# A change to a kernel

A Trainium2 kernel in raw Bass. Each change is traced through the code before it is run; then its result is given, and at the end why.

## The inputs

From the reference program:

~~~python
kernel_name = 'mk_flamingo_gated_d1_seqx_r4_9ecc74'
~~~

The reference program's inputs, by name, type and shape:

~~~text
x: float32 [16, 128, 512]
ctx_2048: float32 [16, 128, 512]
g_xattn: float32 [1]
g_ffn: float32 [1]
L0_xattn_Wq: float32 [128, 128]
L0_xattn_bq: float32 [128]
L0_xattn_Wk: float32 [128, 128]
L0_xattn_bk: float32 [128]
L0_xattn_Wv: float32 [128, 128]
L0_xattn_bv: float32 [128]
L0_xattn_Wo: float32 [128, 128]
L0_xattn_bo: float32 [128]
L0_ffn_gate_up_packed: int32 [2816, 64]
L0_ffn_gate_up_scales: float16 [4, 2816]
L0_ffn_down_packed: int32 [512, 176]
L0_ffn_down_scales: float16 [11, 512]
~~~

## The kernel

This version passes the check below. Parts that the changes do not touch are left out, as marked.

~~~python
from contextlib import ExitStack
import numpy as np
import concourse.bass as bass
from concourse import mybir
ALU = mybir.AluOpType
ACT = mybir.ActivationFunctionType
AXIS_X = mybir.AxisListType.X
F32 = mybir.dt.float32
F32R = mybir.dt.float32r
BF16 = mybir.dt.bfloat16
F16 = mybir.dt.float16
FP8E3 = mybir.dt.float8e3
U32 = mybir.dt.uint32
P = 128
B = 16
T = 512
HEADS = 8
KC = P // HEADS
ROT = KC // 2
KT = T // P
INNER = 1408
IT = INNER // P
GU = 2 * INNER // P
LN_EPS = 1e-5
RMS_EPS = 1e-6
SCORE_SCALE = KC ** -0.5
STACK = 64
PARTS = 3
MAX_ROW = P - 1
OFF = -200.0
QUAD = 4
GROUP = 4
GU_WORDS, DN_WORDS = GU * T // 8, KT * INNER // 8
WORDS = GU_WORDS + DN_WORDS
PIECES = (slice(0, GU_WORDS // 2), slice(GU_WORDS // 2, GU_WORDS), slice(GU_WORDS, WORDS))
UNITS = 4
RING = 3
TILES = HEADS * KT
PER_SLOT = TILES // (UNITS * QUAD)
HALF_LOADS = 10
SPLIT_STORES = 2
def score_tiles(unit, slot):
    ahead, n = (2, 0) if unit == UNITS - 1 else (1, unit + 1)
    first = (n * QUAD + slot) * PER_SLOT
    return ahead, list(range(first, first + PER_SLOT))
def bank_before(at, n):
    return at - (RING if n >= RING else TILES - max(m for m in range(TILES) if m % RING == n) + n)
def turn_of(b, p):
    return b // 2 if isinstance(b, int) else (b - p) // 2
def attend(nc, d, keep):
    with ExitStack() as ctx:
        sb = lambda name, shape, dt: ctx.enter_context(nc.sbuf_tensor(name, shape, dt))
        ps = lambda name, shape, dt: ctx.enter_context(nc.psum_tensor(name, shape, dt))
        sem = lambda name: ctx.enter_context(nc.semaphore(name))
        two = range(2)
# ... lines 56 to 66 left out
        stats = [sb(f"stats{p}", [P, 6], F32) for p in two]
        moments = [sb(f"moments{p}", [P, 2], F32) for p in two]
        rstd = [sb(f"rstd{p}", [P, 2], F32) for p in two]
        proj = [sb(f"proj{p}", [P, 2, T], F32) for p in two]
        swap = [sb(f"swap{p}", [P, T], F32) for p in two]
        split = [sb(f"split{p}", [P, 2, 2, T], F32R) for p in two]
        q_stack = [sb(f"q_stack{p}", [P, HEADS, T], F32R) for p in two]
        k_stack = [sb(f"k_stack{p}", [P, HEADS // 2, T], F32R) for p in two]
        v_ones = [sb(f"v_ones{p}", [P, KT, HEADS, 2 * KC], F32) for p in two]
        x_res = [sb(f"x_res{p}", [P, T], F32) for p in two]
        probs = [sb(f"probs{p}", [P, QUAD, 2, T], F32) for p in two]
        row_max = [sb(f"row_max{p}", [P, HEADS, KT], F32) for p in two]
        neg_max = [sb(f"neg_max{p}", [HEADS * KT, P], F32R) for p in two]
        sums_of = sb("pv_sb", [P, T], F32)
        scale_of = sb("scale_of", [P, T], F32)
        heads_out = sb("heads_out", [P, T], F32)
        quad_out1 = sb("quad_out1", [P, T], F32)
        other_rows = sb("other_rows", [P, 2], F32)
        attn = sb("attn", [P, T], F32)
        wo = sb("wo", [P, P], F32)
        bias_o, gate_bias = sb("bias_o", [P, 1], F32), sb("gate_bias", [P, 1], F32)
        gate_in = sb("gate_in", [P, 2], F32)
# ... lines 89 to 98 left out
        misc_ps = ps("misc_ps", [P, T], F32)
# ... lines 100 to 126 left out
        heads = sem("heads1")
        rests = sem("rests1")
        stored = [sem(f"stored{p}") for p in two]
        v_ready = sem("v_ready")
        half_in = [[sem(f"half_in{p}{h}") for h in two] for p in two]
        x_in = [sem(f"x_in{p}") for p in two]
        scored = sem("scored")
        maxed = sem("maxed")
        max_turned = sem("max_turned")
        max_neg = sem("max_neg")
        max_in = [sem(f"max_in{p}") for p in two]
        st_done = sem("st_done")
        expd = sem("expd")
        pv_done = sem("pv_done")
        pv_out = sem("pv_out")
        passed = sem("passed")
        sums_up = sem("sums_up")
        logs = sem("logs")
        inverses = sem("inverses")
        quad_up = sem("quad_up")
        quad_done = sem("quad_done")
        mixed = sem("mixed")
        attn_ok = sem("attn_ok")
        x_ok = sem("x_ok")
        x_stored = [sem(f"x_stored{p}") for p in two]
        v_cols = [slice(q * KC, (q + 1) * KC) for q in two]
        spread = [[(1 - q) * KC + i % KC for i in range(2 * KC)] for q in two]
        partner = [(i // ROT) * ROT + (i + ROT // 2) % ROT for i in range(32)]
        WEIGHTS, CONSTS, BLANKS = 16 * 3, 16 * 8, 4
        CONSTS_BIAS, CONSTS_ONES, CONSTS_ALL = 5, 7, 8
        half = IT // 2
        parts_of_values = [(vals, rows, part_of, piece, odd) for odd in two for vals, rows, part_of, piece in (
            (keep["gu_vals"], slice(0, half), IT, 0), (keep["gu_vals"], slice(half, IT), IT, 0),
            (keep["gu_vals"], slice(IT, IT + half), IT, 1), (keep["gu_vals"], slice(IT + half, GU), IT, 1),
            (keep["dn_vals"], slice(0, KT // 2), KT, 2), (keep["dn_vals"], slice(KT // 2, KT), KT, 2))]
        starting = lambda b, n: isinstance(b, int) and b < n
        with nc.Block() as block:
            def load_inputs(sp, b, p):
                sp.dma_start(xt[p][:], d["x"][bass.ds(b, 1)].rearrange("a p t -> (a p) t")).then_inc(loaded[p], 16)
                sp.dma_start(ct[p][:], d["ctx"][bass.ds(b, 1)].rearrange("a p t -> (a p) t")).then_inc(loaded[p], 16)
            def load_cv(sp, b):
                sp.dma_start(cv[:], d["ctx"][bass.ds(b, 1)].rearrange("a p t -> (a p) t")).then_inc(cv_in, 16)
            def store_split(sp, b, p):
                sp.wait_ge(rests, 2 * b + 2)
                for w in two:
                    rows = keep["qk_dram"][bass.ds(b, 1), :, :, w * ROT:(w + 1) * ROT].rearrange("a q h c s t -> (a q h) c (s t)")
                    sp.dma_start(rows, split[p][:, w].bitcast(F32).rearrange("p s t -> p (s t)")).then_inc(stored[p], 16)
            def load_half(sp, b, p, h):
                sp.wait_ge(stored[p], turn_of(b, p) * 16 * SPLIT_STORES + 16 * SPLIT_STORES)
                slots = slice(2 * h, 2 * h + 2)
                both = slice(0, 2 * KC)
                for stack, which, parts in ((q_stack, 0, ((0, 1, both), (2 * KC, 1, slice(0, 2 * KC, 2)))),
# ... lines 179 to 181 left out
                    for odd in two:
                        for row, step, take in parts:
                            n = len(range(2 * KC)[take])
                            at = STACK * odd + row
                            rows = stack[p][at:at + (n - 1) * step + 1:step, :, :].bitcast(F32)
                            if which == 0:
                                rows = rows.rearrange("c (j two) t -> c j two t", two=2)[:, :, odd, :]
                            sp.dma_start(rows[:, slots, :], src[odd, take, slots, :]).then_inc(half_in[p][h], 16)
            def load_max(sp, b, p):
                sp.wait_ge(max_neg, b + 1)
                sp.dma_start(q_stack[p][MAX_ROW:MAX_ROW + 1, :, :].bitcast(F32).rearrange("a h t -> a (h t)"),
                             neg_max[p][:].bitcast(F32)).then_inc(max_in[p], 16)
            def load_x(sp, b, p):
                sp.dma_start(x_res[p][:], d["x"][bass.ds(b, 1)].rearrange("a p t -> (a p) t")).then_inc(x_in[p], 16)
            def store_x(sp, b, p):
                sp.wait_ge(x_ok, b + 1)
                sp.dma_start(keep["x_dram"][bass.ds(b, 1)].rearrange("a p t -> (a p) t"), x_res[p][:]).then_inc(x_stored[p], 16)
            def sync_step(sp, b, p, left):
                if left and not starting(b, 1):
                    sp.wait_ge(st_done, b * TILES)
                    load_half(sp, b + 1, 1 - p, 1)
                if left:
                    sp.wait_ge(v_done, b + 1)
                    load_cv(sp, b + 1)
                if left >= 4:
                    sp.wait_ge(pass_done, b + 3)
                    load_inputs(sp, b + 4, p)
                if not starting(b, 2):
                    store_x(sp, b - 2, p)
                if left >= 2:
                    sp.wait_ge(st_done, b * TILES + TILES // 2)
                    load_half(sp, b + 2, p, 0)
                if left >= 3:
                    store_split(sp, b + 3, 1 - p)
                if not starting(b, 2):
                    sp.wait_ge(x_stored[p], turn_of(b, p) * 16)
                    load_x(sp, b, p)
                if left:
                    load_max(sp, b + 1, 1 - p)
            @block.sync
            def _(sp):
# ... lines 223 to 237 left out
                for n in range(2):
                    rows = slice(n * INNER, (n + 1) * INNER)
                    sp.dma_start(packed[:, PIECES[n]].rearrange("p (t w) -> p t w", t=IT),
                                 d["gate_up_packed"][rows, :].rearrange("(t p) w -> p t w", p=P)).then_inc(packed_in[n], 16)
                sp.dma_start(packed[:, PIECES[2]].rearrange("p (t w) -> p t w", t=KT),
                             d["down_packed"].rearrange("(t p) w -> p t w", p=P)).then_inc(packed_in[2], 16)
# ... lines 244 to 256 left out
                for b in two:
                    sync_step(sp, b, b, B - 1 - b)
                with sp.Fori(1, B // 2 - 2) as i:
                    for p in two:
                        sync_step(sp, i * 2 + p, p, 4)
                for b in range(B - 4, B):
                    sync_step(sp, b, b % 2, B - 1 - b)
                for b in (B - 2, B - 1):
                    store_x(sp, b, b % 2)
                for p in two:
                    sp.wait_ge(x_stored[p], 16 * (B // 2))
            def project_rot(pe, n, p, out):
                pe.wait_ge(normed, n + 1)
                pe.wait_ge(loaded[p], turn_of(n, p) * 32 + 32)
                for rows, w, x in ((halves[0], wq, xn), (halves[1], wk, ct)):
                    last = nc.tensor.matmul(out[rows], w[:, halves[0]], x[p][:], start=True, stop=True)
                last.then_inc(rot_done, 1)
            def project_pass(pe, n, p, out):
                for rows, w, x in ((halves[0], wq, xn), (halves[1], wk, ct)):
                    last = nc.tensor.matmul(out[rows], w[:, halves[1]], x[p][:], start=True, stop=True)
                last.then_inc(pass_done, 1)
            def project_v(pe, b):
                pe.wait_ge(cv_in, b * 16 + 16)
                for k in range(KT):
                    last = nc.tensor.matmul(misc_ps[:, k * P:(k + 1) * P], cv[:, k * P:(k + 1) * P], wv[:], start=True, stop=True)
                last.then_inc(v_done, 1)
            def score(pe, b, p, tiles):
                rows = slice(0, MAX_ROW)
                for n in tiles:
                    head, qt = n // KT, n % KT
                    at = b * TILES + n
                    if n % (TILES // 2) == 0:
                        pe.wait_ge(half_in[p][n // (TILES // 2)], turn_of(b, p) * 16 * HALF_LOADS + 16 * HALF_LOADS)
                    if not (starting(b, 1) and n < RING):
                        pe.wait_ge(maxed, bank_before(at, n) + 1)
                    nc.tensor.matmul(s_ps[n % RING][:], q_stack[p][rows, head, qt * P:(qt + 1) * P],
                                     k_stack[p][rows, head // 2, :], start=True, stop=True).then_inc(scored, 1)
            def turn_max(pe, b, p):
                pe.wait_ge(maxed, b * TILES + TILES)
                pe.wait_ge(v_ready, b + 1)
                nc.tensor.transpose(misc_ps[0:HEADS * KT, 0:P], row_max[p][:].rearrange("p h k -> p (h k)"),
                                    keep["ident"][:]).then_inc(max_turned, 1)
# ... lines 299 to 313 left out
            def mix(pe, b):
                pe.wait_ge(quad_done, b * 2 + 2)
                nc.tensor.matmul(misc_ps[:], wo[:], heads_out[:], start=True, stop=True).then_inc(mixed, 1)
            def misc_free(pe, b):
                if starting(b, 2):
                    pe.wait_ge(max_neg, b + 1)
                else:
                    pe.wait_ge(attn_ok, b - 1)
            def tensor_step(pe, b, p, left):
                for unit in range(UNITS):
                    for slot in range(QUAD):
                        ahead, tiles = score_tiles(unit, slot)
                        if ahead > left:
                            tiles = []
                        score(pe, b + ahead, (p + ahead) % 2, tiles[:1])
                        if unit == 0 and slot == 0:
                            pe.wait_ge(max_in[p], turn_of(b, p) * 16 + 16)
                        head = (unit // 2) * QUAD + slot
                        for k in range(2):
                            n = 2 * (unit * QUAD + slot) + k
                            if not (starting(b, 1) and n < RING):
                                pe.wait_ge(expd, bank_before(b * TILES + n, n) + 1)
                            kt = 2 * (unit % 2) + k
                            nc.tensor.matmul(st_ps[n % RING][:], k_stack[p][:, head // 2, kt * P:(kt + 1) * P],
                                             q_stack[p][:, head, :], start=True, stop=True).then_inc(st_done, 1)
                        score(pe, b + ahead, (p + ahead) % 2, tiles[1:])
                        if unit == UNITS - 1 and slot == 0 and left:
# ... lines 341 to 357 left out
                        if unit == 3 and slot == 2 and not starting(b, 1):
                            if left:
                                pe.wait_ge(max_neg, b + 2)
                            else:
                                misc_free(pe, b)
                            mix(pe, b - 1)
            @block.tensor
            def _(pe):
# ... lines 366 to 373 left out
                pe.wait_ge(scales_f32, 2)
                nc.tensor.transpose(pv_ps[:, 0:KT * GU], gu_sc32[:], keep["ident"][0:KT * GU, 0:KT * GU]).then_inc(scales_t, 1)
                nc.tensor.transpose(pv_ps[:, KT * GU:KT * GU + IT * KT], dn_sc32[:],
                                    keep["ident"][0:IT * KT, 0:IT * KT]).then_inc(scales_t, 1)
# ... lines 378 to 393 left out
            def inverse_dev(act, n, p):
                act.wait_ge(stat, n * 2 + 2)
                nc.scalar.activation(rstd[p][:, 0:1], moments[p][:, 1:2], ACT.Ln, bias=eps[:]).then_inc(var_log, 1)
                act.wait_ge(var_log, n + 1)
                nc.scalar.activation(rstd[p][:, 1:2], rstd[p][:, 0:1], ACT.Exp, scale=-0.5).then_inc(dev, 1)
            def bias_rot(act, n, p, rot_ps):
                act.wait_ge(rot_done, n + 1)
                nc.scalar.activation(proj[p][:, 0], rot_ps, ACT.Identity, bias=bias[:, 0:1], scale=scale[:]).then_inc(biased, 1)
            def bias_pass(act, n, p, pass_ps):
                act.wait_ge(pass_done, n + 1)
                if not starting(n, 2):
                    act.wait_ge(rests, n * 2 - 3)
                nc.scalar.activation(proj[p][:, 1], pass_ps, ACT.Identity, bias=bias[:, 1:2], scale=scale[:]).then_inc(biased, 1)
            def head_pass(act, n, p, pass_ps):
                if not starting(n, 2):
                    act.wait_ge(stored[p], turn_of(n, p) * 16 * SPLIT_STORES)
                nc.scalar.activation(split[p][:, 1, 0], pass_ps, ACT.Identity, bias=bias[:, 1:2], scale=scale[:]).then_inc(heads, 1)
            def head_rot(act, n, p):
                act.wait_ge(rotated, n + 1)
                nc.scalar.activation(split[p][:, 0, 0], swap[p][:], ACT.Copy).then_inc(heads, 1)
            def quad_out(act, b, quad):
                act.wait_ge(pv_done, b * UNITS + 2 * quad + 2)
                if not (starting(b, 1) and quad == 0):
                    act.wait_ge(quad_done, b * 2 + quad)
                nc.scalar.activation(sums_of[:], pv_ps[:], ACT.Copy).then_inc(pv_out, 1)
            def quad_inverse(act, b, quad):
                act.wait_ge(sums_up, b * 2 + quad + 1)
                nc.scalar.activation(scale_of[:], scale_of[:], ACT.Ln).then_inc(logs, 1)
                act.wait_ge(logs, b * 2 + quad + 1)
                nc.scalar.activation(scale_of[:], scale_of[:], ACT.Exp, bias=other_rows[:, quad:quad + 1], scale=-1.0).then_inc(inverses, 1)
            def gate(act, b):
                act.wait_ge(mixed, b + 1)
                if not starting(b, 1):
                    act.wait_ge(x_ok, b)
                nc.scalar.activation(attn[:], misc_ps[:], ACT.Identity, bias=gate_bias[:], scale=keep["gates"][:, 0:1]).then_inc(attn_ok, 1)
# ... lines 429 to 486 left out
            def statistics(dve, n, p):
                dve.wait_ge(loaded[p], turn_of(n, p) * 32 + 32)
                nc.vector.bn_stats(stats[p][:], xt[p][:]).then_inc(stat, 1)
                dve.wait_ge(stat, n * 2 + 1)
                dve.sem_inc(passed, 1)
                nc.vector.bn_aggr(moments[p][:], stats[p][:]).then_inc(stat, 1)
            def normalise(dve, n, p):
                dve.wait_ge(dev, n + 1)
                if not starting(n, 2):
                    dve.wait_ge(pass_done, n - 1)
                nc.vector.tensor_scalar(xn[p][:], xt[p][:], moments[p][:, 0:1], rstd[p][:, 1:2], ALU.subtract,
                                        ALU.mult).then_inc(normed, 1)
            def find_partners(dve, n, p):
                dve.wait_ge(biased, n * 2 + 1)
                if not starting(n, 2):
                    dve.wait_ge(rests, n * 2 - 2)
                dve.sem_inc(passed, 1)
                nc.vector.stream_shuffle(swap[p][:], proj[p][:, 0], partner).then_inc(swapped, 1)
            def take_v(dve, b, p):
                dve.wait_ge(v_done, b + 1)
                if not starting(b, 2):
                    dve.wait_ge(pv_done, b * UNITS - UNITS)
                for q in two:
                    quad = slice(q * QUAD, (q + 1) * QUAD)
                    last = nc.vector.tensor_tensor(
                        v_ones[p][:, :, quad, v_cols[q]], misc_ps[:].rearrange("p (k h c) -> p k h c", k=KT, c=KC)[:, :, quad, :],
                        bias_v[:].rearrange("p (h c) -> p h c", c=KC)[:, quad, :].unsqueeze(1).to_broadcast([P, KT, QUAD, KC]),
                        ALU.add)
                last.then_inc(v_ready, 1)
            def maxima(dve, b, p, tiles):
                for n in tiles:
                    head, qt = n // KT, n % KT
                    dve.wait_ge(scored, b * TILES + n + 1)
                    if n == 0 and not starting(b, 2):
                        dve.wait_ge(max_turned, b - 1)
                    nc.vector.tensor_reduce(row_max[p][:, head, qt:qt + 1], s_ps[n % RING][:], AXIS_X,
                                            ALU.max).then_inc(maxed, 1)
            def negate(dve, b, p):
                dve.wait_ge(max_turned, b + 1)
                if not starting(b, 2):
                    dve.wait_ge(max_in[p], turn_of(b, p) * 16)
                nc.vector.tensor_scalar(neg_max[p][:], misc_ps[0:HEADS * KT, 0:P], -1.0, None, ALU.mult).then_inc(max_neg, 1)
            def quad_sums(dve, b, quad):
                dve.wait_ge(pv_out, b * 2 + quad + 1)
                dve.sem_inc(passed, 1)
                nc.vector.stream_shuffle(scale_of[:], sums_of[:], spread[quad]).then_inc(sums_up, 1)
            def nibble_values(dve, n):
                vals, rows, part_of, piece, odd = parts_of_values[n]
                by = (part_a, part_b)[odd][:, PIECES[piece]].bitcast(FP8E3).rearrange("p (t c) -> p t c", t=part_of)
                first = rows.start - (IT if piece == 1 else 0)
                nc.vector.tensor_copy(vals[:, rows, odd, :], by[:, first:first + rows.stop - rows.start, :]).then_inc(vals_ok, 1)
            def vector_step(dve, b, p, left):
                for unit in range(UNITS):
# ... lines 540 to 559 left out
            def _(dve):
# ... lines 561 to 566 left out
                for column in two:
                    nc.vector.tensor_scalar(bias[:, column:column + 1], bias[:, column:column + 1], scale[:], None,
                                            ALU.mult).then_inc(consts, 1)
                for p in two:
                    nc.vector.memset(v_ones[p][:], 1.0).then_inc(consts, 1)
# ... lines 572 to 583 left out
                dve.wait_ge(gated, 1)
                nc.vector.tensor_tensor(gate_bias[:], bias_o[:], keep["gates"][:, 0:1], ALU.mult).then_inc(consts, 1)
                for n, w in enumerate(PIECES):
                    dve.wait_ge(packed_in[n], 16)
# ... lines 588 to 594 left out
                    nc.vector.tensor_tensor(part_a[:, w], part_a[:, w], sign[:, w], ALU.bitwise_or).then_inc(bits, 1)
                    nc.vector.tensor_scalar(packed[:, w], packed[:, w], 0x80808080, None, ALU.bitwise_and).then_inc(bits, 1)
                    dve.wait_ge(bits, 6 * n + 5)
                    nc.vector.tensor_tensor(part_b[:, w], part_b[:, w], packed[:, w], ALU.bitwise_or).then_inc(bits, 1)
                dve.wait_ge(scales_t, 2)
                nc.vector.tensor_copy(keep["gu_sc"][:].rearrange("p g t -> p (g t)"), pv_ps[:, 0:KT * GU]).then_inc(scales_ok, 1)
                nc.vector.tensor_copy(keep["dn_sc"][:].rearrange("p g t -> p (g t)"), pv_ps[:, KT * GU:KT * GU + IT * KT]).then_inc(scales_ok, 1)
                maxima(dve, 0, 0, range(TILES))
                negate(dve, 0, 0)
# ... lines 604 to 612 left out
            def rotate(pool, n, p):
                pool.wait_ge(swapped, n + 1)
                nc.gpsimd.tensor_tensor(proj[p][:, 0], proj[p][:, 0], cos[:], ALU.mult).then_inc(cosine, 1)
                nc.gpsimd.tensor_tensor(swap[p][:], swap[p][:], sin[:], ALU.mult).then_inc(sine, 1)
                pool.wait_ge(cosine, n + 1)
                pool.wait_ge(sine, n + 1)
                nc.gpsimd.tensor_tensor(swap[p][:], swap[p][:], proj[p][:, 0], ALU.add).then_inc(rotated, 1)
            def rest_pass(pool, n, p):
                pool.wait_ge(heads, n * 2 + 1)
                nc.gpsimd.tensor_tensor(split[p][:, 1, 1], proj[p][:, 1], split[p][:, 1, 0].bitcast(F32),
                                        ALU.subtract).then_inc(rests, 1)
            def rest_rot(pool, n, p):
                pool.wait_ge(heads, n * 2 + 2)
                nc.gpsimd.tensor_tensor(split[p][:, 0, 1], swap[p][:], split[p][:, 0, 0].bitcast(F32),
                                        ALU.subtract).then_inc(rests, 1)
            def quad_scale(pool, b, quad):
                pool.wait_ge(inverses, b * 2 + quad + 1)
                if quad == 0:
                    if not starting(b, 1):
                        pool.wait_ge(mixed, b)
                    nc.gpsimd.tensor_tensor(heads_out[:], sums_of[:], scale_of[:], ALU.mult).then_inc(quad_done, 1)
                else:
                    nc.gpsimd.tensor_tensor(quad_out1[:], sums_of[:], scale_of[:], ALU.mult).then_inc(quad_up, 1)
                    pool.wait_ge(quad_up, b + 1)
                    pool.wait_ge(quad_done, b * 2 + 1)
                    nc.gpsimd.tensor_tensor(heads_out[:], heads_out[:], quad_out1[:], ALU.add).then_inc(quad_done, 1)
            def residual(pool, b, p):
                pool.wait_ge(x_in[p], turn_of(b, p) * 16 + 16)
                pool.wait_ge(attn_ok, b + 1)
                nc.gpsimd.tensor_tensor(x_res[p][:], x_res[p][:], attn[:], ALU.add).then_inc(x_ok, 1)
            def pool_step(pool, b, p, left):
                if not starting(b, 2):
                    residual(pool, b - 2, p)
                if left >= 3:
                    rotate(pool, b + 3, 1 - p)
                    rest_pass(pool, b + 3, 1 - p)
                if not starting(b, 1):
                    quad_scale(pool, b - 1, 1)
                if left >= 3:
                    rest_rot(pool, b + 3, 1 - p)
                quad_scale(pool, b, 0)
            @block.gpsimd
            def _(pool):
                for tile in q_stack:
                    nc.gpsimd.memset(tile[:].bitcast(F32), 0.0).then_inc(blank, 1)
                for tile in k_stack:
                    nc.gpsimd.memset(tile[:].bitcast(F32), 1.0).then_inc(blank, 1)
                pool.wait_ge(const_in, CONSTS)
                for n in range(3):
# ... lines 662 to 674 left out
AHEAD = 4
TILES_W = GU + KT * -(-IT // KT)
def feed_forward(nc, d, keep):
    with ExitStack() as ctx:
        sb = lambda name, shape, dt: ctx.enter_context(nc.sbuf_tensor(name, shape, dt))
        ps = lambda name, shape, dt: ctx.enter_context(nc.psum_tensor(name, shape, dt))
        sem = lambda name: ctx.enter_context(nc.semaphore(name))
        two = range(2)
        groups = B // GROUP
        ORDER = [k for bank in ((IT - 2) % 2, (IT - 1) % 2) for k in (2 * bank, 2 * bank + 1)]
        xg = [sb(f"xg{p}", [P, GROUP, T], F32) for p in two]
# ... lines 686 to 693 left out
        silu = [sb(f"silu{p}", [P, T], F32) for p in two]
        hidden = [sb(f"hidden{p}", [P, T], F32) for p in two]
# ... lines 696 to 699 left out
        y_out = sb("y_out", [P, GROUP, T], F32)
# ... lines 701 to 709 left out
        heads = sem("heads3")
        rests = sem("rests3")
        gu_done = sem("gu_done")
        silu_ok = sem("silu_ok")
        hid_ok = sem("hid_ok")
        h_heads = sem("h_heads")
        h_rests = sem("h_rests")
        h_bf16s = sem("h_bf16s")
        down = sem("down")
        squared = sem("squared")
        rooted = sem("rooted")
        scaled = sem("scaled3")
        y_ok = sem("y_ok")
        stored = sem("stored3")
        gu_vals, dn_vals, gu_sc, dn_sc = (keep[n] for n in ("gu_vals", "dn_vals", "gu_sc", "dn_sc"))
        wtile = silu + hidden
        wt_ps = [y_ps[:, p, :].rearrange("p (k o) -> p k o", o=P) for p in range(AHEAD)]
        w_scaled = [sem("w_scaled_dve"), sem("w_scaled_pool")]
        w_turned = sem("w_turned")
        w_heads = sem("w_heads")
        w_rests = sem("w_rests")
        chunks = [(t, g0, min(KT, IT - g0)) for t in range(KT) for g0 in range(0, IT, KT)]
        LOOPED = GU // AHEAD
        STATS, LN, TURN = (LOOPED - 1) * AHEAD, LOOPED * AHEAD, GU + 2
        def source(t):
            if isinstance(t, int) and t >= GU:
                row, g0, n = chunks[t - GU]
                return n, [dn_vals[:, row, o, g0 * 64:(g0 + n) * 64] for o in range(2)], dn_sc[:, g0:g0 + n, row]
            return (KT, [gu_vals[:, bass.ds(t, 1), o, :].rearrange("p a c -> p (a c)") for o in range(2)],
                    gu_sc[:, :, bass.ds(t, 1)].rearrange("p g a -> p (g a)"))
        def place(kind, t):
            if isinstance(t, int) and t >= GU:
                row, g0, n = chunks[t - GU]
                return keep["dn_" + kind][:, g0:g0 + n, row * P:(row + 1) * P]
            return keep["gu_" + kind][:, :, bass.ds(t * P, P)]
        def scale_tile(tensor_tensor, t, p):
            n, vals, scales = source(t)
            for odd in range(2):
                out = wtile[p][:, 0:n * P].rearrange("p (g c two) -> p g c two", g=n, two=2)[:, :, :, odd]
                last = tensor_tensor(out, vals[odd].rearrange("p (g c) -> p g c", g=n),
                                     scales.unsqueeze(2).to_broadcast([P, n, P // 2]), ALU.mult)
            last.then_inc(w_scaled[0 if p == 0 else 1], 1)
        with nc.Block() as block:
            @block.sync
            def _(sp):
                def load(g, p):
                    sp.dma_start(xg[p][:], keep["x_dram"][bass.ds(g * GROUP, GROUP)].rearrange("j p t -> p j t")).then_inc(xg_in[p], 16)
                def store(g):
                    sp.wait_ge(y_ok, g * GROUP + GROUP)
                    sp.dma_start(d["out"][bass.ds(g * GROUP, GROUP)].rearrange("j p t -> p j t"), y_out[:]).then_inc(stored, 16)
                for p in two:
                    load(p, p)
                with sp.Fori(0, groups // 2 - 1) as i:
                    for p in two:
                        g = i * 2 + p
                        store(g)
                        load(g + 2, p)
                for p in two:
                    store(groups - 2 + p)
                sp.wait_ge(stored, 16 * groups)
            def weight_rest(dve, t, p):
                dve.wait_ge(w_heads, t + 1)
                nc.vector.tensor_tensor(place("rest", t), wt_ps[p][:, 0:source(t)[0], :], place("head", t).bitcast(F32),
                                        ALU.subtract).then_inc(w_rests, 1)
                if p == 0 and not (isinstance(t, int) and t + AHEAD >= TILES_W):
                    scale_tile(nc.vector.tensor_tensor, t + AHEAD, p)
            def statistics(dve, g, i, p):
                dve.wait_ge(xg_in[p], i * 16 + 16)
                for j in range(GROUP):
                    nc.vector.bn_stats(stats[:, j, :], xg[p][:, j, :]).then_inc(stat, 1)
                for j in range(GROUP):
                    dve.wait_ge(stat, g * 8 + j + 1)
                    nc.vector.bn_aggr(moments[:, j, :], stats[:, j, :]).then_inc(stat, 1)
            def normalise(dve, g, p):
                dve.wait_ge(dev, g + 1)
                nc.vector.reciprocal(rstd[:, 1, :], rstd[:, 0, :]).then_inc(inv, 1)
                dve.wait_ge(inv, g + 1)
                for j in range(GROUP):
                    nc.vector.tensor_scalar(xn[:, j, :], xg[p][:, j, :], moments[:, j, 0:1], rstd[:, 1, j:j + 1],
                                            ALU.subtract, ALU.mult).then_inc(normed, 1)
            def input_rests(dve, g, part):
                for n in (2 * part, 2 * part + 1):
                    k = ORDER[n]
                    dve.wait_ge(heads, g * 8 + 2 * n + 2)
                    nc.vector.tensor_tensor(x_rest[:, k], gu_ps[k // 2][:, k % 2], x_head[:, k].bitcast(F32),
                                            ALU.subtract).then_inc(rests, 1)
            def vector_group(dve, i, p, last):
                g = i * 2 + p
                for t in range(IT):
                    at = g * IT + t
                    dve.wait_ge(silu_ok, at + 1)
                    if not (isinstance(g, int) and g == 0 and t < 2):
                        dve.wait_ge(h_bf16s, at - 1)
                    nc.vector.tensor_tensor(hidden[t % 2][:], gu_ps[t % 2][:, 1], silu[t % 2][:], ALU.mult).then_inc(hid_ok, 1)
                    dve.wait_ge(h_heads, at + 1)
                    nc.vector.tensor_tensor(h_rest[t % 2][:], hidden[t % 2][:], h_head[t % 2][:].bitcast(F32),
                                            ALU.subtract).then_inc(h_rests, 1)
                    if t == IT // 2 and not last:
                        statistics(dve, g + 1, i + p, 1 - p)
# ... lines 809 to 815 left out
                dve.wait_ge(scaled, g * 2 + 1)
                nc.vector.tensor_scalar(rms[:, 2, :], rms[:, 2, :], keep["gates"][:, 1:2], None, ALU.mult).then_inc(scaled, 1)
                dve.wait_ge(scaled, g * 2 + 2)
                for j in range(GROUP):
                    nc.vector.scalar_tensor_tensor(y_out[:, j, :], y_ps[:, j, :], rms[:, 2, j:j + 1], xg[p][:, j, :],
                                                   ALU.mult, ALU.add).then_inc(y_ok, 1)
            @block.vector
            def _(dve):
# ... lines 824 to 846 left out
            def weight_head(act, t, p):
                act.wait_ge(w_turned, t + 1)
                nc.scalar.activation(place("head", t), wt_ps[p][:, 0:source(t)[0], :], ACT.Copy).then_inc(w_heads, 1)
            @block.gpsimd
            def _(pool):
                def step(t, p):
                    if not (isinstance(t, int) and t < AHEAD):
                        pool.wait_ge(w_turned, t - AHEAD + 1)
                    scale_tile(nc.gpsimd.tensor_tensor, t, p)
                for p in range(1, AHEAD):
# ... lines 857 to 863 left out
            def deviations(act, g):
                act.wait_ge(stat, g * 8 + 8)
                nc.scalar.activation(rstd[:, 0, :], moments[:, :, 1], ACT.Sqrt, bias=eps[:, 0:1]).then_inc(dev, 1)
            def input_heads(act, g, part):
                for n in (2 * part, 2 * part + 1):
                    k = ORDER[n]
                    act.wait_ge(turned, g * KT + n + 1)
                    nc.scalar.activation(x_head[:, k], gu_ps[k // 2][:, k % 2], ACT.Copy).then_inc(heads, 1)
                    nc.scalar.activation(x_bf16[:, k], gu_ps[k // 2][:, k % 2], ACT.Copy).then_inc(heads, 1)
            def scalar_group(act, g, last):
                for t in range(IT):
                    at = g * IT + t
                    act.wait_ge(gu_done, at + 1)
                    nc.scalar.activation(silu[t % 2][:], gu_ps[t % 2][:, 0], ACT.Silu).then_inc(silu_ok, 1)
                    if t == IT - 1 and not last:
                        input_heads(act, g + 1, 0)
                    act.wait_ge(hid_ok, at + 1)
                    if not (isinstance(g, int) and g == 0 and t < 2):
                        act.wait_ge(down, at - 1)
                    nc.scalar.activation(h_head[t % 2][:], hidden[t % 2][:], ACT.Copy).then_inc(h_heads, 1)
                    nc.scalar.activation(h_bf16[t % 2][:], hidden[t % 2][:], ACT.Copy).then_inc(h_bf16s, 1)
                    if t == IT // 2 and not last:
                        deviations(act, g + 1)
                if not last:
                    input_heads(act, g + 1, 1)
                act.wait_ge(down, g * IT + IT)
                if not (isinstance(g, int) and g == 0):
                    act.wait_ge(stored, g * 16)
                for j in range(GROUP):
                    nc.scalar.activation(y_out[:, j], y_ps[:, j, :], ACT.Square, accum_out=rms[:, 0, j:j + 1]).then_inc(squared, 1)
                act.wait_ge(squared, g * GROUP + GROUP)
                nc.scalar.activation(rms[:, 1, :], rms[:, 0, :], ACT.Sqrt, bias=eps[:, 1:2], scale=1.0 / T).then_inc(rooted, 1)
            @block.scalar
            def _(act):
                with act.Fori(0, LOOPED) as i:
                    for p in range(AHEAD):
                        weight_head(act, i * AHEAD + p, p)
                for t in range(LOOPED * AHEAD, TILES_W):
                    if t == LN:
# ... lines 903 to 911 left out
                scalar_group(act, groups - 1, True)
            def turn_weight(pe, t, p):
                rounds = t // AHEAD if isinstance(t, int) else (t - p) // AHEAD
                pe.wait_ge(w_scaled[0 if p == 0 else 1], rounds + 1 if p == 0 else rounds * (AHEAD - 1) + p)
                if not (isinstance(t, int) and t < AHEAD):
                    pe.wait_ge(w_rests, t - AHEAD + 1)
                for k in range(source(t)[0]):
                    last = nc.tensor.transpose(wt_ps[p][:, k, :], wtile[p][:, k * P:(k + 1) * P], keep["ident"][:])
                last.then_inc(w_turned, 1)
            def gate_up(pe, g, t):
                at = g * IT + t
                if t == 0:
                    pe.wait_ge(heads, g * 8 + 8)
                    pe.wait_ge(rests, g * 4 + 4)
                elif t > 1:
                    pe.wait_ge(hid_ok, at - 1)
                for half, col in ((0, t * P), (1, INNER + t * P)):
                    for k in range(KT):
                        head = keep["gu_head"][:, k, col:col + P]
                        nc.tensor.matmul(gu_ps[t % 2][:, half], head, x_head[:, k], start=(k == 0), stop=False)
                        nc.tensor.matmul(gu_ps[t % 2][:, half], head, x_rest[:, k], start=False, stop=False)
                    for k in range(KT):
                        last = nc.tensor.matmul(gu_ps[t % 2][:, half], keep["gu_rest"][:, k, col:col + P], x_bf16[:, k],
                                                start=False, stop=(k == KT - 1))
                last.then_inc(gu_done, 1)
            def project_down(pe, g, t, first):
                at = g * IT + t
                pe.wait_ge(h_heads, at + 1)
                pe.wait_ge(h_rests, at + 1)
                pe.wait_ge(h_bf16s, at + 1)
                if t == 0 and not first:
                    pe.wait_ge(y_ok, g * GROUP)
                for j in range(GROUP):
                    cols = slice(j * P, (j + 1) * P)
                    for n, (h, w) in enumerate(((h_head, "dn_head"), (h_rest, "dn_head"), (h_bf16, "dn_rest"))):
                        last = nc.tensor.matmul(y_ps[:, j, :], h[t % 2][:, cols], keep[w][:, t, :],
                                                start=(t == 0 and n == 0), stop=(t == IT - 1 and n == 2))
                last.then_inc(down, 1)
            def turn_inputs(pe, g, part):
                if part == 0:
                    pe.wait_ge(normed, g * GROUP + GROUP)
                for k in ORDER[2 * part:2 * part + 2]:
                    for j in range(GROUP):
                        last = nc.tensor.transpose(gu_ps[k // 2][:, k % 2, j * P:(j + 1) * P], xn[:, j, k * P:(k + 1) * P],
                                                   keep["ident"][:])
                    last.then_inc(turned, 1)
            def tensor_group(pe, g, first, last):
                for t in range(IT):
                    gate_up(pe, g, t)
                    if t == IT - 1 and not last:
                        pe.wait_ge(hid_ok, g * IT + IT - 1)
                        turn_inputs(pe, g + 1, 0)
                    if t:
                        project_down(pe, g, t - 1, first)
                if not last:
                    pe.wait_ge(hid_ok, g * IT + IT)
                    turn_inputs(pe, g + 1, 1)
                project_down(pe, g, IT - 1, first)
            @block.tensor
            def _(pe):
                for p in range(AHEAD):
                    turn_weight(pe, p, p)
                with pe.Fori(1, LOOPED) as i:
                    for p in range(AHEAD):
                        turn_weight(pe, i * AHEAD + p, p)
                for t in range(LOOPED * AHEAD, TILES_W):
                    if t == TURN:
                        for part in two:
                            turn_inputs(pe, 0, part)
                    turn_weight(pe, t, t % AHEAD)
                pe.wait_ge(w_rests, TILES_W)
                tensor_group(pe, 0, True, False)
                with pe.Fori(1, groups - 1) as g:
                    tensor_group(pe, g, False, False)
                tensor_group(pe, groups - 1, False, True)
def build(nc, d):
    with ExitStack() as ctx:
        sb = lambda name, shape, dt: ctx.enter_context(nc.sbuf_tensor(name, shape, dt))
        keep = {
            "ident": sb("ident", [P, P], F32),
            "gu_vals": sb("gu_vals", [P, GU, 2, T // 2], BF16),
            "dn_vals": sb("dn_vals", [P, KT, 2, INNER // 2], BF16),
            "gu_sc": sb("gu_sc", [P, KT, GU], F32),
            "dn_sc": sb("dn_sc", [P, IT, KT], F32),
            "gates": sb("gates", [P, 2], F32),
            "qk_dram": nc.dram_tensor("qk_scratch", [B, 2, HEADS, KC, 2, T], F32).ap(),
            "x_dram": nc.dram_tensor("x_scratch", [B, P, T], F32).ap(),
        }
        attend(nc, d, keep)
        keep.update({
            "gu_head": sb("gu_head", [P, KT, 2 * INNER], F32R),
            "gu_rest": sb("gu_rest", [P, KT, 2 * INNER], BF16),
            "dn_head": sb("dn_head", [P, IT, T], F32R),
            "dn_rest": sb("dn_rest", [P, IT, T], BF16),
        })
        feed_forward(nc, d, keep)
def kernel(**inputs):
# ... lines 1009 to 1019 left out
    arrays = {
# ... lines 1021 to 1026 left out
        "cos": np.tile(cos, (2 * HEADS, 1)).astype(np.float32), "sin": np.tile(sin, (2 * HEADS, 1)).astype(np.float32),
# ... lines 1028 to 1030 left out
    d = {name: nc.dram_tensor(name + "_dram", v.shape, mybir.dt.from_np(v.dtype), kind="ExternalInput").ap()
         for name, v in arrays.items()}
    d["out"] = nc.dram_tensor("out_dram", (B, P, T), F32, kind="ExternalOutput").ap()
# ... lines 1034 to 1037 left out
~~~

## The check

Each version is built for the chip and then run in the instruction-level simulator with its race detector on. The run must end, and the outputs must be finite and agree with the reference within bounds. A version can fail by a data race, a semaphore race, a deadlock, NaN or inf, wrong values, a read of memory that it has not written, or a refusal by the build. The simulator fills memory that was never written with NaN and refuses most reads of bytes that still belong to an earlier tile.

## Change 1, to the kernel above

~~~diff
--- before.py
+++ after.py
@@ -26,7 +26,7 @@
 SCORE_SCALE = KC ** -0.5
 STACK = 64
 PARTS = 3
-MAX_ROW = P - 1
+MAX_ROWS = 2
 OFF = -200.0
 QUAD = 4
 GROUP = 4
@@ -76,7 +76,7 @@
         x_res = [sb(f"x_res{p}", [P, T], F32) for p in two]
         probs = [sb(f"probs{p}", [P, QUAD, 2, T], F32) for p in two]
         row_max = [sb(f"row_max{p}", [P, HEADS, KT], F32) for p in two]
-        neg_max = [sb(f"neg_max{p}", [HEADS * KT, P], F32R) for p in two]
+        neg_max = [sb(f"neg_max{p}", [HEADS * KT, MAX_ROWS, P], F32R) for p in two]
         sums_of = sb("pv_sb", [P, T], F32)
         scale_of = sb("scale_of", [P, T], F32)
         heads_out = sb("heads_out", [P, T], F32)
@@ -133,6 +133,7 @@
         scored = sem("scored")
         maxed = sem("maxed")
         max_turned = sem("max_turned")
+        max_head = sem("max_head")
         max_neg = sem("max_neg")
         max_in = [sem(f"max_in{p}") for p in two]
         st_done = sem("st_done")
@@ -148,7 +149,7 @@
         mixed = sem("mixed")
         attn_ok = sem("attn_ok")
         x_ok = sem("x_ok")
-        x_stored = [sem(f"x_stored{p}") for p in two]
+        x_stored = keep["x_stored"]
         v_cols = [slice(q * KC, (q + 1) * KC) for q in two]
         spread = [[(1 - q) * KC + i % KC for i in range(2 * KC)] for q in two]
         partner = [(i // ROT) * ROT + (i + ROT // 2) % ROT for i in range(32)]
@@ -189,8 +190,10 @@
                             sp.dma_start(rows[:, slots, :], src[odd, take, slots, :]).then_inc(half_in[p][h], 16)
             def load_max(sp, b, p):
                 sp.wait_ge(max_neg, b + 1)
-                sp.dma_start(q_stack[p][MAX_ROW:MAX_ROW + 1, :, :].bitcast(F32).rearrange("a h t -> a (h t)"),
-                             neg_max[p][:].bitcast(F32)).then_inc(max_in[p], 16)
+                for r in range(MAX_ROWS):
+                    row = P - MAX_ROWS + r
+                    sp.dma_start(q_stack[p][row:row + 1, :, :].bitcast(F32).rearrange("a h t -> a (h t)"),
+                                 neg_max[p][:, r, :].bitcast(F32)).then_inc(max_in[p], 16)
             def load_x(sp, b, p):
                 sp.dma_start(x_res[p][:], d["x"][bass.ds(b, 1)].rearrange("a p t -> (a p) t")).then_inc(x_in[p], 16)
             def store_x(sp, b, p):
@@ -263,8 +266,6 @@
                     sync_step(sp, b, b % 2, B - 1 - b)
                 for b in (B - 2, B - 1):
                     store_x(sp, b, b % 2)
-                for p in two:
-                    sp.wait_ge(x_stored[p], 16 * (B // 2))
             def project_rot(pe, n, p, out):
                 pe.wait_ge(normed, n + 1)
                 pe.wait_ge(loaded[p], turn_of(n, p) * 32 + 32)
@@ -281,7 +282,7 @@
                     last = nc.tensor.matmul(misc_ps[:, k * P:(k + 1) * P], cv[:, k * P:(k + 1) * P], wv[:], start=True, stop=True)
                 last.then_inc(v_done, 1)
             def score(pe, b, p, tiles):
-                rows = slice(0, MAX_ROW)
+                rows = slice(0, P - MAX_ROWS)
                 for n in tiles:
                     head, qt = n // KT, n % KT
                     at = b * TILES + n
@@ -327,7 +328,7 @@
                             tiles = []
                         score(pe, b + ahead, (p + ahead) % 2, tiles[:1])
                         if unit == 0 and slot == 0:
-                            pe.wait_ge(max_in[p], turn_of(b, p) * 16 + 16)
+                            pe.wait_ge(max_in[p], (turn_of(b, p) + 1) * 16 * MAX_ROWS)
                         head = (unit // 2) * QUAD + slot
                         for k in range(2):
                             n = 2 * (unit * QUAD + slot) + k
@@ -524,8 +525,12 @@
             def negate(dve, b, p):
                 dve.wait_ge(max_turned, b + 1)
                 if not starting(b, 2):
-                    dve.wait_ge(max_in[p], turn_of(b, p) * 16)
-                nc.vector.tensor_scalar(neg_max[p][:], misc_ps[0:HEADS * KT, 0:P], -1.0, None, ALU.mult).then_inc(max_neg, 1)
+                    dve.wait_ge(max_in[p], turn_of(b, p) * 16 * MAX_ROWS)
+                head, rest = neg_max[p][:, 0, :], neg_max[p][:, 1, :]
+                nc.vector.tensor_scalar(head, misc_ps[0:HEADS * KT, 0:P], -1.0, None, ALU.mult).then_inc(max_head, 1)
+                dve.wait_ge(max_head, b + 1)
+                nc.vector.scalar_tensor_tensor(rest, misc_ps[0:HEADS * KT, 0:P], -1.0, head.bitcast(F32), ALU.mult,
+                                               ALU.subtract).then_inc(max_neg, 1)
             def quad_sums(dve, b, quad):
                 dve.wait_ge(pv_out, b * 2 + quad + 1)
                 dve.sem_inc(passed, 1)
@@ -716,13 +721,14 @@
         h_rests = sem("h_rests")
         h_bf16s = sem("h_bf16s")
         down = sem("down")
+        y_done = sem("y_done")
         squared = sem("squared")
         rooted = sem("rooted")
         scaled = sem("scaled3")
         y_ok = sem("y_ok")
         stored = sem("stored3")
         gu_vals, dn_vals, gu_sc, dn_sc = (keep[n] for n in ("gu_vals", "dn_vals", "gu_sc", "dn_sc"))
-        wtile = silu + hidden
+        wtile = [xg[1][:, j, :] for j in range(AHEAD)]
         wt_ps = [y_ps[:, p, :].rearrange("p (k o) -> p k o", o=P) for p in range(AHEAD)]
         w_scaled = [sem("w_scaled_dve"), sem("w_scaled_pool")]
         w_turned = sem("w_turned")
@@ -730,7 +736,7 @@
         w_rests = sem("w_rests")
         chunks = [(t, g0, min(KT, IT - g0)) for t in range(KT) for g0 in range(0, IT, KT)]
         LOOPED = GU // AHEAD
-        STATS, LN, TURN = (LOOPED - 1) * AHEAD, LOOPED * AHEAD, GU + 2
+        STATS, LN, TURN, BEHIND = (LOOPED - 1) * AHEAD, LOOPED * AHEAD, GU, GU + 6
         def source(t):
             if isinstance(t, int) and t >= GU:
                 row, g0, n = chunks[t - GU]
@@ -755,10 +761,14 @@
                 def load(g, p):
                     sp.dma_start(xg[p][:], keep["x_dram"][bass.ds(g * GROUP, GROUP)].rearrange("j p t -> p j t")).then_inc(xg_in[p], 16)
                 def store(g):
-                    sp.wait_ge(y_ok, g * GROUP + GROUP)
-                    sp.dma_start(d["out"][bass.ds(g * GROUP, GROUP)].rearrange("j p t -> p j t"), y_out[:]).then_inc(stored, 16)
-                for p in two:
-                    load(p, p)
+                    for j in range(GROUP):
+                        sp.wait_ge(y_ok, g * GROUP + j + 1)
+                        sp.dma_start(d["out"][bass.ds(g * GROUP + j, 1)].rearrange("a p t -> (a p) t"), y_out[:, j]).then_inc(stored, 16)
+                load(0, 0)
+                for stored_p in keep["x_stored"]:
+                    sp.wait_ge(stored_p, 16 * (B // 2))
+                sp.wait_ge(w_turned, TILES_W)
+                load(1, 1)
                 with sp.Fori(0, groups // 2 - 1) as i:
                     for p in two:
                         g = i * 2 + p
@@ -766,7 +776,7 @@
                         load(g + 2, p)
                 for p in two:
                     store(groups - 2 + p)
-                sp.wait_ge(stored, 16 * groups)
+                sp.wait_ge(stored, 16 * B)
             def weight_rest(dve, t, p):
                 dve.wait_ge(w_heads, t + 1)
                 nc.vector.tensor_tensor(place("rest", t), wt_ps[p][:, 0:source(t)[0], :], place("head", t).bitcast(F32),
@@ -886,10 +896,13 @@
                         deviations(act, g + 1)
                 if not last:
                     input_heads(act, g + 1, 1)
-                act.wait_ge(down, g * IT + IT)
                 if not (isinstance(g, int) and g == 0):
-                    act.wait_ge(stored, g * 16)
+                    act.wait_ge(stored, g * 16 * GROUP)
                 for j in range(GROUP):
+                    if j < GROUP - 1:
+                        act.wait_ge(y_done, g * (GROUP - 1) + j + 1)
+                    else:
+                        act.wait_ge(down, g * IT + IT)
                     nc.scalar.activation(y_out[:, j], y_ps[:, j, :], ACT.Square, accum_out=rms[:, 0, j:j + 1]).then_inc(squared, 1)
                 act.wait_ge(squared, g * GROUP + GROUP)
                 nc.scalar.activation(rms[:, 1, :], rms[:, 0, :], ACT.Sqrt, bias=eps[:, 1:2], scale=1.0 / T).then_inc(rooted, 1)
@@ -946,6 +959,8 @@
                     for n, (h, w) in enumerate(((h_head, "dn_head"), (h_rest, "dn_head"), (h_bf16, "dn_rest"))):
                         last = nc.tensor.matmul(y_ps[:, j, :], h[t % 2][:, cols], keep[w][:, t, :],
                                                 start=(t == 0 and n == 0), stop=(t == IT - 1 and n == 2))
+                    if t == IT - 1 and j < GROUP - 1:
+                        last.then_inc(y_done, 1)
                 last.then_inc(down, 1)
             def turn_inputs(pe, g, part):
                 if part == 0:
@@ -958,6 +973,11 @@
             def tensor_group(pe, g, first, last):
                 for t in range(IT):
                     gate_up(pe, g, t)
+                    if first and t == 0:
+                        for tile in range(BEHIND, TILES_W):
+                            turn_weight(pe, tile, tile % AHEAD)
+                    if first and t == 1:
+                        pe.wait_ge(w_rests, TILES_W)
                     if t == IT - 1 and not last:
                         pe.wait_ge(hid_ok, g * IT + IT - 1)
                         turn_inputs(pe, g + 1, 0)
@@ -974,12 +994,12 @@
                 with pe.Fori(1, LOOPED) as i:
                     for p in range(AHEAD):
                         turn_weight(pe, i * AHEAD + p, p)
-                for t in range(LOOPED * AHEAD, TILES_W):
+                for t in range(LOOPED * AHEAD, BEHIND):
                     if t == TURN:
                         for part in two:
                             turn_inputs(pe, 0, part)
                     turn_weight(pe, t, t % AHEAD)
-                pe.wait_ge(w_rests, TILES_W)
+                pe.wait_ge(w_rests, GU)
                 tensor_group(pe, 0, True, False)
                 with pe.Fori(1, groups - 1) as g:
                     tensor_group(pe, g, False, False)
@@ -993,6 +1013,7 @@
             "dn_vals": sb("dn_vals", [P, KT, 2, INNER // 2], BF16),
             "gu_sc": sb("gu_sc", [P, KT, GU], F32),
             "dn_sc": sb("dn_sc", [P, IT, KT], F32),
+            "x_stored": [ctx.enter_context(nc.semaphore(f"x_stored{p}")) for p in range(2)],
             "gates": sb("gates", [P, 2], F32),
             "qk_dram": nc.dram_tensor("qk_scratch", [B, 2, HEADS, KC, 2, T], F32).ap(),
             "x_dram": nc.dram_tensor("x_scratch", [B, P, T], F32).ap(),
~~~

### Trace

1. Hunks in order, without judgement.
 - `MAX_ROW` becomes `MAX_ROWS = 2`, and `neg_max[p]` becomes `[32, 2, 128]` F32R.
 - `max_head` is new. `x_stored` now comes from `keep`, created in `build`.
 - `load_max` issues two DMAs, to rows 126 and 127 of `q_stack[p]`.
 - The final `x_stored` waits at the end of `attend` on SP are removed.
 - `score` reads rows 0..125, and the `max_in` thresholds double.
 - `negate` writes a head and a rest.
 - `y_done` is new, and `wtile` moves from `silu + hidden` to the four rows of `xg[1]`.
 - `TURN` goes 24 → 22, and `BEHIND = 28`.
 - Output stores are split per j. `load(1, 1)` is delayed behind `x_stored` and `w_turned`.
 - ACT waits on `y_done` per bank. PE turns tiles 28..33 inside group 0.

2. `negate`, operands. The head is -max rounded to F32R. The rest is `(misc * -1.0) - head`. There is one PSUM input and one SBUF input, both starting at partition 0, which is within the one-PSUM-input rule. The read of `head` is a same-engine read after write, closed by `dve.wait_ge(max_head, b + 1)`. `max_neg` is raised only by the second instruction, so PE cannot reuse `misc_ps` early.

3. `max_in` counts. Batch 0 gives 2 × 16 = 32, and PE waits (0 + 1) * 32. Batch 2 waits 32 before rewriting `neg_max[0]`. Batch 14 has turn 7, so DVE waits 224 and PE waits 256. Could the next round's increments meet an earlier threshold? Its DMAs need `max_neg` for b + 2, and that `negate` first waits for this round in full. Both DMAs of a round are required, so the sum is unambiguous.

4. Rows 126 and 127. The q loads occupy rows 0..47 and 64..111: 32 rows plus 16 from `2 * KC`. `q_stack` is blanked to 0 and `k_stack` to 1.0. The K row list is partly left out, so the 1.0 in K row 126 is not shown directly. `score` stops at 125, so it never reads a row that `load_max` is writing.

5. `x_dram` order. Does `load(0, 0)` read batches 0..3 too early? `sync_step` at b = 14 waits `x_stored[0]` ≥ 112 and at b = 15 waits `x_stored[1]` ≥ 112. Batches 0..13 have therefore landed. Later groups follow the two waits for 128. DRAM is closed, and the semaphores survive because they live in `keep`.

6. SBUF side of the same removal. The last SP commands in `attend` are `store_x` for 14 and 15, which read `x_res[0]` and `x_res[1]`. The deleted waits were the only ones in the printed lines for those two. The `ExitStack` then frees `x_res`, and `feed_forward` allocates over it. What lands there?
 - `keep` before attend: 512 + 22528 + 11264 + 352 + 176 + 8 = 34840 bytes.
 - From `stats` to `x_res` in attend: 80 + 8192 + 4096 + 16384 + 32768 + 16384 + 8192 = 86096, plus the left-out first tensors H. So `x_res[0]` starts near 120936 + H.
 - H contains at least `xt`, `ct`, `cv`, `xn` and the weights if they are declared there, about 16 to 21 KiB with `cos` and `sin`. `x_res` then spans roughly 137..146 thousand.
 - After attend: 34840 + 45056 + 22528 + 22528 + 11264 = 136216. `xg[0]` is 136216..144408 and `xg[1]` is 144408..152600.
 The two `x_res` buffers (4096 bytes) fall inside `xg` under a stack allocator.

7. Who writes `xg` first? SP runs `load(0, 0)` as its first command, before the `stored_p` waits. DVE and GpSimd run `scale_tile` into `wtile`, which is now `xg[1]`, also with no wait on `x_stored`. The Trainium skill's DMA page says that two DMAs through the same engine are unordered, and that only the completion semaphore says data has landed. An engine barrier at the end of the block does not by itself supply that count. Whether the block exit also waits for DMAs is not shown.

8. `wtile` against `load(1, 1)`. `sp.wait_ge(w_turned, TILES_W)` requires the transposes of all 34 tiles, the last readers of `wtile`. Rewrites by tile t + 4 follow `w_turned` on GpSimd, or `w_heads` on DVE. Closed.

9. PE order. `LOOPED` = 5, so tiles 0..19 run in the loops, then 20 and 21, the inputs, then 22..27. `wait_ge(w_rests, 22)` covers all `gu_*` tiles. `gate_up(0, 0)` needs `heads` 8 and `rests` 4, after which tiles 28..33 follow. If the left-out DVE and ACT schedules place the input parts within a few tiles of `TURN`, there is no cycle. If they stood behind tile 28 there would be one. Those lines are left out, in the `_(dve)` body and the ACT tile loop.

10. `y_ps` reuse. `project_down(0, 0)` at t = 1 comes after `pe.wait_ge(w_rests, TILES_W)`, so the `wt_ps` readers have ended. `gate_up(0, 1)` uses only `gu_ps[1]`.

11. `y_done`. Three increments per group: group 0 waits 1, 2, 3 and group 3 waits 10, 11, 12. j = 3 waits `down` at 11(g + 1). Each j has its own 2 KiB bank, so ACT reads bank 0 while PE writes banks 1..3 without collision. The rewrite of `y_out` waits `stored` ≥ 64g, all four stores of every earlier group. The end count is 16 × 16 = 256.

12. `load(g + 2, p)` follows the fourth `y_ok` wait of group g, so `xg[p]` has no reader left. Within `store`, `y_out[:, j]` is disjoint from the row DVE writes next.

13. Weighing. The max split, the bank-wise squares and the moved transposes close by their waits. What stays open is the read of `x_res` by the last two stores against the first writes of `xg[1]`. For `xg[1]`, which DVE and GpSimd write with no wait on `x_stored`, it is unordered in the printed lines, and the address estimate puts them on the same bytes. A deadlock through unseen placement ranks below it. The forecast is a data race. The doubt is the block's exit and the exact addresses.

Verdict before the run: it fails with a data race (chance of passing: 42 in 100).

### Result

The version read memory that it had not written, or went out of bounds.

~~~text
RuntimeError: Attempt to read data for sbuf tensor x_res1 (id: 47) accessed memory that's potentially conflicting with
  - xg1 (line 684, 
~~~

## Trying a fix

Steps 6 and 7 found it: `x_res1` (id 47) is still the source of the store for batch 15 while its bytes belong to `xg1`, made through the `sb` lambda at line 684 of the failing version. The removed `x_stored` waits set it off. The message is cut after that line number.

~~~diff
--- before.py
+++ after.py
@@ -267,4 +267,6 @@
                 for b in (B - 2, B - 1):
                     store_x(sp, b, b % 2)
+                for p in two:
+                    sp.wait_ge(x_stored[p], 16 * (B // 2))
             def project_rot(pe, n, p, out):
                 pe.wait_ge(normed, n + 1)
~~~

Each parity has eight stores, so both waits reach 128 before SP leaves the first block and any engine writes `xg`. The waits in `feed_forward` remain and are already met. No space or increment count changes. The remaining risk is a fault that this one hid: the left-out vector and scalar schedules around `TURN`, or the exact bounds of the K rows. The printed waits of the other hunks close, so passing is likely. Chance of passing: 87 in 100.

The patched version passed the check.

The run confirms that the two restored waits cure the fault, though it was not on a chip. They give up the overlap of the last two stores with the start of `feed_forward`. Its own loop over `keep["x_stored"]` is now redundant and could go. That every other engine is held as well rests on how a `Block` ends, which is not printed. No hunk was run alone.

## Why change 1 failed

The deciding rule is one of lifetime: once a tensor has left its scope, a compute engine may write a new tensor over its bytes only when the DMAs that use the old one have finished. It comes from the stack scopes in the code, and the check applies it as a read through a tensor whose bytes may have a new owner. Before the change, the two waits for `16 * (B // 2)` at the end of SP's part of `attend` kept it. A chip is exposed too: the Trainium skill's DMA page makes the completion semaphore the guarantee, so a late store could copy weight values into `x_dram`.

The trace in hindsight. Steps 6 and 7 reached the place; step 13 gave it the wrong name: "The forecast is a data race." It treated the overlap as two unordered accesses. It did not ask how the check reports a read through a tensor whose scope has closed and whose bytes have a new owner. The check lists reads of bytes that belong to another tile separately.

The byte sums recount correctly (34840, 86096, 136216). The conclusion that both buffers "fall inside `xg`" rests on an estimated H, though. For `x_res[1]`, starting at 122984 + H, to meet `xg[1]` at 144408..152600, H must exceed 19376 and stay below 29616, ignoring padding. Only the upper part of the estimated 16 to 21 KiB does that. The message confirms the second pair only.

The deadlock doubt in step 9 did not occur; the patched version has the same tile order.

To carry over. When a change moves a DMA completion wait from the end of one allocation scope into the next, check that the DMA's SBUF operand outlives the scope, or that nothing writes its bytes before the moved wait. If neither holds and the DMA reads the operand, this checker may report a read of reallocated memory instead of a data race.
